# A change to a kernel

A Trainium2 kernel in raw Bass. Each change is traced through the code before it is run; then its result is given, and at the end why.

## The inputs

From the reference program:

~~~python
kernel_name = 'mk_flamingo_gated_d2_seqx_r8_74a391'
~~~

The reference program's inputs, by name, type and shape:

~~~text
x: float32 [8, 128, 128]
ctx_1024: float32 [8, 120, 128]
g_xattn: float32 [2]
g_ffn: float32 [2]
L0_xattn_ln_gamma: float32 [128]
L0_xattn_ln_beta: float32 [128]
L0_xattn_w_q: float32 [128, 1024]
L0_xattn_w_kv: float32 [128, 2048]
L0_xattn_w_out: float32 [1024, 128]
L0_xattn_b_out: float32 [128]
L0_xattn_gate: float32 [1]
L0_ffn_gate_w: float32 [128, 8]
L0_ffn_gate_b: float32 [8]
L0_ffn_w1: float32 [8, 128, 256]
L0_ffn_b1: float32 [8, 256]
L0_ffn_w2: float32 [8, 256, 128]
L0_ffn_b2: float32 [8, 128]
L1_xattn_Wq: float32 [128, 128]
L1_xattn_bq: float32 [128]
L1_xattn_Wk: float32 [128, 128]
L1_xattn_bk: float32 [128]
L1_xattn_Wv: float32 [128, 128]
L1_xattn_bv: float32 [128]
L1_ffn_Wr1: float32 [128, 32]
L1_ffn_br1: float32 [32]
L1_ffn_Wr2: float32 [32, 8]
L1_ffn_br2: float32 [8]
L1_ffn_Ws1: float32 [128, 512]
L1_ffn_bs1: float32 [512]
L1_ffn_Ws2: float32 [512, 128]
L1_ffn_bs2: float32 [128]
L1_ffn_We1: float32 [8, 128, 512]
L1_ffn_be1: float32 [8, 512]
L1_ffn_We2: float32 [8, 512, 128]
L1_ffn_be2: float32 [8, 128]
~~~

## The kernel

This version passes the check below. Parts that the changes do not touch are left out, as marked.

~~~python
import concourse.bass as bass
from concourse import mybir
from contextlib import ExitStack
F32 = mybir.dt.float32
F32R = mybir.dt.float32r
BF16 = mybir.dt.bfloat16
I32 = mybir.dt.int32
U32 = mybir.dt.uint32
ALU = mybir.AluOpType
ACT = mybir.ActivationFunctionType
AX = mybir.AxisListType.X
BANKS = 8
EPS = 1e-5
def flamingo_kernel(nc: bass.Bass, t, out: bass.AP):
    B, TOK, C = t["x"].shape
    SK = t["ctx_1024"].shape[1]
    INNER = t["L0_xattn_w_q"].shape[1]
    DH = 64
    H = INNER // DH
    CH = INNER // 128
    N = B * TOK
    HALF = N // 2
    HB = B // 2
    KHALF = HB * SK
    SCALE0 = float(DH) ** -0.5
    SCALE1 = float(C) ** -0.5
    E = t["L0_ffn_w1"].shape[0]
# ... lines 28 to 32 left out
    HG = 4
    GROUPS = H // HG
    STEPS = B * GROUPS
    TILES = 2 * HALF // 128 + E - 1
    TG = 4
    TGROUPS = -(-TILES // TG)
    SLOTS = TILES * 128
    PAGES = HALF // 128
    RING = 3
    CW = C + 2
    FREE = 1 + 2 * HALF
    def group_tiles(g):
        return range(TG * g, min(TG * (g + 1), TILES))
    LT, LPV, LY = 3, 4, 7
    X0, X0N = "x", "x normed"
    schedule = []
    def expert_units(p):
        return [(1, p, e) for e in range(E)]
    def route_items(n, p):
        return [("logits", n, p), ("top", n, p), ("hot", n, p), ("weights", n, p), ("wT", n, p), ("b2", n, p)]
    def tile_items(lag=2):
        for j in range(TILES + lag):
            if j < TILES:
                if j % TG == TG - 2 and j // TG + 1 < TGROUPS:
                    schedule.append(("gT", j // TG + 1))
                schedule.append(("upt", j))
            if j >= lag:
                schedule.append(("dnt", j - lag))
    def norm_items(n, p):
        return [("stats", n, p), ("xhat", n, p), ("xT", n, p)]
    AHEAD = 7
    ahead_of_tiles = [(3, 0, E)] + [(3, 0, e) for e in range(AHEAD)]
    behind_tiles = [(3, 1, E)] + [(3, 0, e) for e in range(AHEAD, E)]
    units = expert_units(0) + expert_units(1) + ahead_of_tiles + behind_tiles
    unit_at = {unit: u for u, unit in enumerate(units)}
    chunks_of = {1: HC0, 3: HC1}
    def add_units(mine, between):
        rest = list(between)
        def some():
            if rest:
                schedule.extend(rest.pop(0))
        for n, p, e in mine:
            u = unit_at[(n, p, e)]
            schedule.extend(("up", n, p, e, c) for c in range(chunks_of[n]))
            some()
            if u:
                schedule.append(("down", *units[u - 1]))
            some()
        return rest
    def parts_of(unit):
        return [("part", *unit, i) for i in range(HB)]
    def add_second_units(mine, between, last, into_last):
        rest = list(between)
        summed = []
        def some():
            if rest:
                schedule.extend(rest.pop(0))
        for unit in mine:
            schedule.extend(("up", *unit, c) for c in range(0, HC1 // 2))
            if last is not None and last[0] == 1:
                schedule.append(("down", *last))
                last = None
            schedule.extend(summed)
            some()
            schedule.extend(("up", *unit, c) for c in range(HC1 // 2, HC1))
            some()
            if last is not None:
                schedule.extend(parts_of(last)[0:HB // 2])
                some()
                schedule.extend(parts_of(last)[HB // 2:])
                some()
                summed = [("down", *last)]
            last = unit
        schedule.extend(parts_of(last)[0:HB // 2])
        schedule.extend(summed)
        schedule.extend(into_last)
        schedule.extend(parts_of(last)[HB // 2:])
        schedule.append(("down", *last))
        return rest
    def one_by_one(items):
        return [[item] for item in items]
    schedule += [("ctxT", 0), ("split", "w_v", 0), ("split", "w_v", 1), ("ctxT", 1)]
    schedule += [("v0", 0, 0), ("v0", 0, 1), ("stats", X0, 0), ("v0", 1, 0), ("v0", 1, 1)]
    schedule += [("split", "w_k", 0), ("xhat", X0, 0), ("stats", X0, 1), ("v0", 2, 0), ("v0", 2, 1)]
    schedule += [("stats", X0N, 0), ("split", "w_k", 1), ("xhat", X0, 1), ("v0", 3, 0), ("v0", 3, 1)]
    schedule += [("cols",), ("xhat", X0N, 0), ("stats", X0N, 1), ("v0", 4, 0), ("v0", 4, 1)]
    schedule += [("split", "w_q", 0), ("xhat", X0N, 1), ("split", "w_q", 1)]
    schedule += [("v0", b, p) for b in range(5, B) for p in range(2)]
    for c in range(CH):
        schedule += [("k0", c, p) for p in range(2)]
        schedule += {3: [("xT", 0, 0)], 4: [("xT", 0, 1)], 7: [("xbias", 0)]}.get(c, [])
    schedule += [("q0", c, 0) for c in range(CH)]
    late_queries = ((0, 1, 2, 3), (4, 5, 6, 7))
    for i, chunks in enumerate(late_queries):
        schedule.append(("attend", i))
        schedule += [("q0", c, 1) for c in chunks]
    first_done = HB * GROUPS - 1 + LY + 1
    early = first_done - 5
    ahead = {early: ("stats", 1, (0, HB // 2)), early + 1: ("xhat", 1, (0, HB // 2))}
    spaced = dict(zip((0, 1, 4, 7, 8, 9, 10, 12), [("stats", 1, (HB // 2, HB)), ("xhat", 1, (HB // 2, HB)),
                                                   ("xT", 1, 0), *route_items(1, 0)[:-1]]))
    tail = expert_units(0)[:3]
    for i in range(len(late_queries), STEPS + LY):
        schedule.append(("attend", i))
        if 4 <= i < 4 + 2 * E and i % 2 == 0:
            schedule.append(("split", "w1", (i - 4) // 2))
        if i in ahead:
            schedule.append(ahead[i])
        if i - first_done in spaced:
            schedule.append(spaced[i - first_done])
        if i in (STEPS, STEPS + 2, STEPS + 4):
            add_units([tail.pop(0)], [])
    n_tail = 3 - len(tail)
    def with_gaps(items, after):
        return [part for item in items for part in ([[item], []] if item[0] in after else [[item]])]
    attend1 = {p: with_gaps(norm_items(2, p) + [("q1", p), ("s1", p), ("s1exp", p), ("pT1", p), ("o1", p)], ("xhat",))
               for p in range(2)}
    into_ff1 = [[("stats", 3, 0)], [("xhat", 3, 0)], [], [], [("xT", 3, 0)], [("r1", 0)],
                [("xbias", 3, 0), ("logits", 3, 0), ("lexp", 3, 0)]]
    splits = [("split", "we1", i) for i in range(E + 1)]
    rest = add_units(expert_units(0)[n_tail:], [[("stats", 1, 1), ("b2", 1, 0)]] + one_by_one(
        [("xhat", 1, 1), ("k1", 0), ("xT", 1, 1), ("logits", 1, 1), ("top", 1, 1), ("v1", 0),
         ("hot", 1, 1), ("weights", 1, 1), ("k1", 1), ("v1", 1), ("wT", 1, 1), ("b2", 1, 1)]))
    chain = [[]] + attend1[0] + into_ff1
    chain = [(rest[k] if k < len(rest) else []) + items for k, items in enumerate(chain)]
    chain = [splits[k:k + 1] + items for k, items in enumerate(chain)]
    chain[0] = [("consts",)] + chain[0]
    rest = add_units(expert_units(1), chain)
    scatters = [("scatter", i) for i in range(HB)]
    rest = [[("stats", 2, 1)], sum(rest, []), [("xhat", 2, 1)], [("xT", 2, 1)], [("q1", 1)],
            [("s1", 1), ("s1exp", 1)], [("top", 3, 0), ("tau", 0)], [("hot", 3, 0), ("weights", 3, 0)], [("pT1", 1)],
            [("wT", 3, 0), ("o1", 1), ("stats", 3, 1)],
            [], [("xhat", 3, 1), ("b2", 3, 0)], [("xT", 3, 1)], [("r1", 1)],
            [("logits", 3, 1), ("lexp", 3, 1), ("xbias", 3, 1)], [("top", 3, 1), ("hot", 3, 1)], [],
            [("rank",), *scatters],
            [("tiles",)], [("pages",)], [("tau", 1)], [("weights", 3, 1)],
            [("wT", 3, 1), ("bias",)], [("b2", 3, 1)]]
    rest = add_second_units(ahead_of_tiles, rest, units[unit_at[ahead_of_tiles[0]] - 1], [("gT", 0)])
    for items in rest:
        schedule.extend(items)
    tile_items()
    add_second_units(behind_tiles, [], None, [])
    schedule.insert(-1, ("comb",))
    def by_scalar(item):
        return item[0] == "v0" or item[2] == 1 or (item[0] == "q0" and item[1] % 2 == 1)
    def part_key(item):
        _, n, p, e, i = item
        return ("down2" if (n, p, e) == units[-1] and i >= HB // 2 else "down", n, p, e)
    fill_at = {}
    fills_of_bank = [0] * BANKS
    def plan(key, bank):
        fill_at[key] = (bank, fills_of_bank[bank])
        fills_of_bank[bank] += 1
    FILLS = ("ctxT", "cols", "v0", "k0", "xT", "q0", "logits", "wT", "b2", "k1", "v1", "q1", "s1", "pT1", "o1",
             "r1", "up", "rank", "bias", "gT", "upt")
    S0_BANKS = (0, 1, 5, 7)
    turn = downs = 0
    step = -1
    for item in schedule:
        if item[0] in FILLS and 0 <= step < STEPS + LY - 1:
            spare = (4, 6) if item[0] == "q0" else (0, 1) if item[0] == "up" else (6,)
            plan(item, spare[turn % len(spare)])
            turn += 1
        elif item[0] in FILLS:
            plan(item, turn % 6)
            turn += 1
        elif item[0] == "dnt" or (item[0] == "down" and item[1] == 1):
            plan(item, 6 + downs % 2)
            downs += 1
        elif item[0] == "part" and (item[4] == 0 or item[1:] == (*units[-1], HB // 2)):
            plan(part_key(item), 6 + downs % 2)
            downs += 1
        elif item[0] == "attend":
            i = step = item[1]
            if i < STEPS and i % 2 == 0:
                plan(("s0", i), S0_BANKS[i % 4])
                plan(("s0", i + 1), S0_BANKS[i % 4 + 1])
            if 0 <= i - LT < STEPS:
                plan(("pT0", i - LT), 2 + i % 2)
            if 0 <= i - LPV < STEPS and (i - LPV) % 2:
                plan(("o0", i - LPV), 4)
            if 0 <= i - LY < STEPS and (i - LY) % GROUPS == GROUPS - 1:
                plan(("y0", (i - LY) // GROUPS), 6)
    with ExitStack() as ctx:
        def sb(name, shape, dt=F32):
            return ctx.enter_context(nc.sbuf_tensor(f"{name}_sb", shape, dt))
        def sem(name):
            return ctx.enter_context(nc.semaphore(name))
        bank = [ctx.enter_context(nc.psum_tensor(f"bank{i}", [128, 512], F32)) for i in range(BANKS)]
        bank_full = [sem(f"bank_full{i}") for i in range(BANKS)]
        bank_read = [sem(f"bank_read{i}") for i in range(BANKS)]
        def ps(key):
            return bank[fill_at[key][0]]
        def full(key):
            return bank_full[fill_at[key][0]]
        def read(key):
            return bank_read[fill_at[key][0]]
        def wait_full(eng, key):
            b, n = fill_at[key]
            eng.wait_ge(bank_full[b], n + 1)
        def wait_read(eng, key):
            b, n = fill_at[key]
            eng.wait_ge(bank_read[b], n + 1)
        def open_bank(eng, key):
            b, n = fill_at[key]
            if n:
                eng.wait_ge(bank_read[b], n)
            return bank[b]
# ... lines 241 to 243 left out
        xnT_hi, xnT_lo = sb("xnT_hi", [C, N], F32R), sb("xnT_lo", [C, N], F32R)
        xhat_wide = sb("xhat", [128, B, CW])
        xhat = xhat_wide[:, :, 0:C]
        xnT = sb("xnT", [C, N])
        w_q = sb("w_q", [C, INNER])
# ... lines 249 to 260 left out
        ROW_G = ROW_BS1 + HC1
        ROWS = ROW_G + 5
# ... lines 263 to 276 left out
        minus_half = sb("minus_half", [128, B])
        stats = sb("stats", [128, B, 6])
        mv = sb("mv", [128, B, 2])
        veps = sb("veps", [128, B])
        rstd = sb("rstd", [128, B])
        logits = sb("logits", [128, B, E])
        probs = sb("probs", [128, B, E])
        small = sb("small", [128, B])
        small2 = sb("small2", [128, B])
        psum1 = sb("psum1", [128, B])
        top = sb("top", [128, B, 8])
        top_at = sb("top_at", [128, B, 8], U32)
        top_atf = sb("top_atf", [128, B, 8])
# ... lines 290 to 292 left out
        with ExitStack() as turn1:
            def sb1(name, shape, dt=F32):
                return turn1.enter_context(nc.sbuf_tensor(f"{name}_sb", shape, dt))
# ... lines 296 to 301 left out
        hot = sb("hot", [128, 2, B, E])
# ... lines 303 to 348 left out
        comb_w = sb("comb_w", [128, HB, 2])
        hT = sb("hT", [128, 2, HC1, HALF])
        q1T = sb("q1T", [C, N])
        k1T = sb("k1T", [C, B * SK])
        v1 = sb("v1", [SK, B, C])
        r1T = sb("r1T", [R1, N])
        p1 = p0_ring[:].rearrange("p r h k -> p (r h) k")[:, 0:B, :]
        pT1 = w_out[0:SK]
        oT = w_kv[:, :].rearrange("p (r c q) -> p r c q", r=2, q=128)
        def w1_tile(j):
            per = E * HID0 // HID1
            if j < per:
                return w1[:].rearrange("p e h -> p (e h)")[:, HID1 * j:HID1 * (j + 1)]
            if j < 2 * per:
                return w2[:].rearrange("p e k c -> p (e k c)")[:, HID1 * (j - per):HID1 * (j - per + 1)]
            return w1_after[:, HID1 * (j - 2 * per):HID1 * (j - 2 * per + 1)]
        x_rows_wide = w_kv[:, 0:TILES * CW].rearrange("p (j c) -> p j c", c=CW)
        x_rows = x_rows_wide[:, :, 0:C]
        y_of = w_q[:, :].rearrange("p (k b c) -> p k b c", k=2, c=C)
        xsT = pT0_all[:].rearrange("p r h q -> p r (h q)")
        hT_t = p0_ring[:].rearrange("p r h k -> p (r h k)")[:, 0:RING * HC1 * 128] \
            .rearrange("p (r c q) -> p r c q", r=RING, q=128)
        xs_hbm = nc.dram_tensor("xs_hbm", (E * HALF + 128, CW), F32).ap()
        ys_hbm = nc.dram_tensor("ys_hbm", (FREE + SLOTS, C), F32).ap()
# ... lines 373 to 393 left out
        dve_chain = sem("dve_chain")
        pool_chain = sem("pool_chain")
        var_ready = sem("var_ready")
        rstd_ready = sem("rstd_ready")
        xhat_ready = sem("xhat_ready")
        probs_ready = sem("probs_ready")
        probs1_ready = sem("probs1_ready")
        bias1_ready = sem("bias1_ready")
        hi_ready = sem("hi_ready")
        lo_ready_dve = sem("lo_ready_dve")
        lo_ready_pool = sem("lo_ready_pool")
        x_split = sem("x_split")
        ctx_split = sem("ctx_split")
        x_ready = sem("x_ready")
        router_in = sem("router_in")
        router_exp = sem("router_exp")
        weights_ready = sem("weights_ready")
        stored = sem("stored")
        w1_landed = [sem(f"w1_landed{j}") for j in range(TILES)]
        xs_landed = [sem(f"xs_landed{j}") for j in range(TILES)]
        scattered = sem("scattered")
        gathered = [sem(f"gathered{i}") for i in range(HB)]
        tables_ready = sem("tables_ready")
        sel_ready = sem("sel_ready")
        tile_e_ready = sem("tile_e_ready")
        tile_e_map = sem("tile_e_map")
        tile_hot_ready = sem("tile_hot_ready")
        slots_ready = sem("slots_ready")
        targets_ready = sem("targets_ready")
        returned = sem("returned")
        def split_cols(name, i):
            width = HID0 if name == "w1" else 512
            return slice(width * i, width * (i + 1))
        def half_of(p):
            if isinstance(p, tuple):
                return slice(*p)
            return slice(HB * p, HB * (p + 1))
        def bcast_rows(src, rows):
            return src.rearrange("(a n) -> a n", a=1).partition_broadcast(rows)
        block = ctx.enter_context(nc.Block())
        LOAD_COUNT = {"cols": 8, "rows": 4, "gates": 3, "router": 5, "wqkv1": 3, "we1": 2, "we2": 2}
        def wait_loaded(eng, name):
            eng.wait_ge(loaded[name], 16 * LOAD_COUNT.get(name, 1))
        row = lambda v: v.rearrange("(a n) -> a n", a=1)
        @block.sync
        def _(sp):
            def load(dst, src, name):
                sp.dma_start(dst, src).then_inc(loaded[name], 16)
            load(ctx_tok[:, 0:HB], t["ctx_1024"][0:HB].rearrange("b s c -> s b c"), "ctx_0")
            load(w_kv[:, INNER:], t["L0_xattn_w_kv"][:, INNER:], "w_v")
# ... lines 444 to 446 left out
            load(w_q[:], t["L0_xattn_w_q"], "w_q")
            sp.wait_ge(zeroed, 1)
            load(col_rows[ROW_B1:ROW_BE1, :], t["L0_ffn_b1"].rearrange("e (k p) -> (e k) p", p=128), "cols")
            load(col_rows[ROW_BE1:ROW_BS1, :], t["L1_ffn_be1"].rearrange("e (k p) -> (e k) p", p=128), "cols")
# ... lines 451 to 465 left out
            load(xs_hbm.rearrange("(j s) c -> s j c", s=64),
                 zero_rows.unsqueeze(1).broadcast_to([64, E * HALF // 64 + 2, CW]), "xs_clear")
            wait_full(sp, ("s0", STEPS - 1))
            wait_full(sp, ("o0", STEPS - 1))
            load(we1[:, 0, :], t["L1_ffn_Ws1"], "we1")
            load(we1[:, 1:], t["L1_ffn_We1"].rearrange("e c h -> c e h"), "we1")
            load(be1[:], t["L1_ffn_be1"], "be1")
            e_regs = [ctx.enter_context(sp.register(f"w1_of_tile{j}")) for j in range(TILES)]
            page_regs = [ctx.enter_context(sp.register(f"page_of_tile{j}")) for j in range(TILES)]
            sp.wait_ge(tile_e_ready, 1)
            sp.reg_load(e_regs, tile_e[0:1, :])
            sp.reg_load(page_regs, page_of[0:1, :])
            wait_read(sp, ("down", 1, 1, E - 1))
            def load_w1(js):
                for j in js:
                    e = sp.snap(e_regs[j], min_val=0, max_val=E - 1)
                    sp.dma_start(w1_tile(j), t["L1_ffn_We1"][bass.ds(e, 1), :, :].rearrange("a c h -> (a c) h")) \
                        .then_inc(w1_landed[j], 16)
            load_w1(range(0, TG))
            sp.wait_ge(scattered, 16 * 2 * HB)
            pages = xs_hbm.rearrange("(j s) c -> j s c", s=128)
            for g in range(TGROUPS):
                for j in group_tiles(g):
                    page = sp.snap(page_regs[j], min_val=0, max_val=E * PAGES)
                    sp.dma_start(x_rows_wide[:, j, :], pages[bass.ds(page, 1), :, :].rearrange("a s c -> (a s) c")) \
                        .then_inc(xs_landed[j], 16)
                load_w1(range(TG * (g + 1), min(TG * (g + 2), TILES)))
            sp.wait_ge(returned, 16 * TILES)
            for i in range(HB):
                for k in range(2):
                    at = HALF * k + 1 + 128 * i
                    sp.dma_start(y_of[:, k, i, :], ys_hbm[at:at + 128, :]).then_inc(gathered[i], 16)
            for i, b in enumerate([*range(HB, B), *range(0, HB, 2)]):
                sp.wait_ge(x_ready, i + 1 if b >= HB else HB + b + 1)
                sp.dma_start(out[b], x[:, b, :]).then_inc(stored, 16)
            sp.wait_ge(stored, 16 * B)
        @block.gpsimd
        def _(pool):
            nc.gpsimd.memset(col_rows_all[:], 0.0).then_inc(zeroed, 1)
            nc.gpsimd.memset(ident[:], 0.0).then_inc(pool_chain, 1)
            pool.wait_ge(pool_chain, 1)
            nc.gpsimd.affine_select(out=ident[:], in_=ident[:], compare_op=ALU.not_equal, fill=1.0,
                                    base=0, pattern=[[-1, 128]], channel_multiplier=1).then_inc(ident_ready, 1)
            nc.gpsimd.memset(minus_half[:], -0.5).then_inc(consts_ready, 1)
            for e in range(E):
                nc.gpsimd.memset(iota_e[:, e:e + 1], float(e)).then_inc(consts_ready, 1)
            pool.wait_ge(consts_ready, E + 1)
            def load(dst, src, name):
                pool.dma_start(dst, src).then_inc(loaded[name], 16)
            late = [
                (bv_row[:], bcast_rows(t["L1_xattn_bv"], SK), "rows"),
                (bs2_row[:], bcast_rows(t["L1_ffn_bs2"], 128), "rows"),
                (gate_b_row[:], bcast_rows(t["L0_ffn_gate_b"], 128), "rows"),
# ... lines 519 to 527 left out
            ]
            norms = splits = 0
            for item in schedule:
                if item[0] == "split":
                    splits += 1
                    if item[1] != "w_v":
                        raw, hi, lo = parts[item[1]]
                        at = split_cols(*item[1:])
                        pool.wait_ge(hi_ready, splits)
                        nc.gpsimd.tensor_tensor(lo[:, at], raw[:, at], hi[:, at].bitcast(F32), ALU.subtract) \
                            .then_inc(lo_ready_pool, 1)
                    if item == ("split", "w_q", 1):
                        for load_args in late[:4]:
                            load(*load_args)
                elif item[0] == "attend" and 0 <= item[1] - 1 < STEPS:
# ... lines 543 to 546 left out
                    if 8 <= j < len(late) + 4:
                        load(*late[j - 4])
                elif item[0] == "consts":
                    wait_full(pool, ("s0", STEPS - 1))
                    wait_full(pool, ("o0", STEPS - 1))
# ... lines 552 to 570 left out
                elif item[0] == "scatter":
                    i = item[1]
                    if i == 0:
                        pool.wait_ge(slots_ready, 1)
                        pool.wait_ge(loaded["xs_clear"], 16)
                    else:
                        pool.wait_ge(scattered, 16 * 2 * i)
                    for k in range(2):
# ... lines 579 to 582 left out
                elif item[0] == "dnt":
# ... lines 584 to 586 left out
                    pool.indirect_dma_start(
                        out=ys_hbm, out_offset=bass.IndirectOffsetOnAxis(
                            ap=targets[:, j:j + 1].bitcast(U32), axis=0),
                        in_=x_rows[:, j, :], in_offset=None).then_inc(returned, 16)
# ... lines 591 to 598 left out
        def _(act):
            def copy_out(key, dst, src):
                wait_full(act, key)
                nc.scalar.copy(dst, src).then_inc(read(key), 1)
            shifted = biases1 = 0
            gates_done = False
            for item in schedule:
                kind = item[0]
                if kind == "split":
# ... lines 608 to 610 left out
                    wait_loaded(act, name)
                    nc.scalar.copy(hi[:, at], raw[:, at]).then_inc(hi_ready, 1)
                elif kind == "v0":
                    _, b, p = item
# ... lines 615 to 622 left out
                elif kind == "q0" and by_scalar(item):
                    _, c, p = item
                    wait_full(act, item)
                    nc.scalar.mul(qT[:, c, HALF * p:HALF * (p + 1)], ps(item)[:, :], SCALE0).then_inc(read(item), 1)
                elif kind == "attend":
                    i = item[1]
# ... lines 629 to 653 left out
                elif (kind == "logits" and item[1] == 1) or kind == "lexp":
                    bs = half_of(item[2])
                    shifted += 1
                    act.wait_ge(router_in, shifted)
                    nc.scalar.activation(probs[:, bs], logits[:, bs], ACT.Exp).then_inc(router_exp, 1)
                elif kind == "tau":
                    bs = half_of(item[1])
# ... lines 661 to 663 left out
                elif kind == "s1exp":
# ... lines 665 to 668 left out
                    for i, b in enumerate(range(HB * p, HB * (p + 1))):
                        nc.scalar.activation(p1[:, b, :], ps(key)[:, SK * i:SK * (i + 1)], ACT.Exp,
                                             bias=small[:, b:b + 1], accum_out=psum1[:, b:b + 1]) \
                            .then_inc(read(key) if i == HB - 1 else probs1_ready, 1)
                elif kind == "up":
                    _, n, p, e, c = item
                    u = unit_at[(n, p, e)]
                    if u >= 2:
                        wait_full(act, ("down", *units[u - 2]))
                    wait_full(act, item)
                    if n == 1:
# ... lines 680 to 695 left out
            for b in range(1, HB, 2):
                act.wait_ge(x_ready, HB + b + 1)
                act.dma_start(out[b], x[:, b, :]).then_inc(stored, 16)
        @block.vector
        def _(dve):
            chain = [0]
            def link(ins):
                chain[0] += 1
                ins.then_inc(dve_chain, 1)
                dve.wait_ge(dve_chain, chain[0])
            def copy_out(key, dst, src):
                wait_full(dve, key)
                nc.vector.tensor_copy(dst, src).then_inc(read(key), 1)
            def split_two(raw, hi, lo, signal):
                link(nc.vector.tensor_copy(hi, raw))
                nc.vector.tensor_tensor(lo, raw, hi.bitcast(F32), ALU.subtract).then_inc(signal, 1)
# ... lines 712 to 750 left out
            for item in schedule:
# ... lines 752 to 759 left out
                elif kind == "split":
                    splits += 1
                    if item[1] == "w_v":
                        raw, hi, lo = parts[item[1]]
                        at = split_cols(*item[1:])
                        dve.wait_ge(hi_ready, splits)
                        nc.vector.tensor_tensor(lo[:, at], raw[:, at], hi[:, at].bitcast(F32), ALU.subtract) \
                            .then_inc(lo_ready_dve, 1)
# ... lines 768 to 826 left out
                elif kind == "logits":
# ... lines 828 to 831 left out
                    wait_full(dve, item)
                    nc.vector.tensor_tensor(logits[:, bs], lg, bias, ALU.add).then_inc(read(item), 1)
                    wait_read(dve, item)
                    link(nc.vector.tensor_reduce(small[:, bs], logits[:, bs], AX, ALU.max))
# ... lines 836 to 856 left out
                elif kind == "hot":
# ... lines 858 to 860 left out
                    for k in range(2):
                        last = nc.vector.tensor_tensor(
                            hot[:, k, bs], top_atf[:, bs, k:k + 1].broadcast_to([128, HB, E]),
                            iota_e[:].unsqueeze(1).broadcast_to([128, HB, E]), ALU.is_equal)
                    link(last)
                    if n == 3 and p == 1:
                        dve.wait_ge(tables_ready, 2 + TILES + PAGES + 1 + HB + 1)
                        link(nc.vector.tensor_scalar(xhat_wide[:, bs, C + 1], top_atf[:, bs, 1], 1.0, None, ALU.add))
                        nc.vector.tensor_tensor(sel[:, 0:HB, :], hot[:, 0, bs], hot[:, 1, bs], ALU.add) \
                            .then_inc(sel_ready, 1)
                elif kind == "weights":
                    _, n, p = item
                    bs = half_of(p)
                    gate = tanhs[:, 2:3] if n == 1 else tanhs[:, 3:4]
                    if n == 3:
                        exps += 1
# ... lines 877 to 880 left out
                        if p == 1:
                            nc.vector.tensor_scalar(comb_w[:], topw[:, bs, :], gate, None, ALU.mult)
                    tw = topw if n == 3 else top
                    for k in range(2):
                        last = nc.vector.tensor_tensor(hotw[:, k], hot[:, k, bs],
                                                       tw[:, bs, k:k + 1].broadcast_to([128, HB, E]), ALU.mult)
                    link(last)
# ... lines 888 to 891 left out
                elif kind == "rank":
                    wait_full(dve, item)
                    link(nc.vector.scalar_tensor_tensor(
                        out=slot_of[:], in0=iota_e[:].unsqueeze(1).broadcast_to([128, HB, E]), scalar=float(HALF),
                        in1=ps(item)[:, 0:HB * E].rearrange("p (b e) -> p b e", e=E), op0=ALU.mult, op1=ALU.add))
                    for k in range(2):
                        last = nc.vector.tensor_tensor(slot_k[:, k], hot[:, k, HB:B], slot_of[:], ALU.mult)
                    link(last)
                    link(nc.vector.tensor_reduce(slot_f[:], slot_k[:], AX, ALU.add))
# ... lines 901 to 932 left out
                    copy_out(item, bias_t[:].rearrange("p c j -> p (c j)"), ps(item)[:, 0:HC1 * TILES])
                elif kind == "gT":
                    g = item[1]
                    js = group_tiles(g)
                    if g >= 2:
                        wait_full(dve, ("upt", group_tiles(g - 2).stop - 1))
                    copy_out(item, xsT[:, g % 2, 0:128 * len(js)], ps(item)[:, 0:128 * len(js)])
                    at = slice(js.start, js.stop)
                    for j in js:
                        dve.wait_ge(xs_landed[j], 16)
                    nc.vector.scalar_tensor_tensor(out=pad_f[:, at], in0=x_rows_wide[:, at, C], scalar=0.0,
                                                   in1=free_row[:, at], op0=ALU.is_equal, op1=ALU.mult)
                    link(nc.vector.scalar_tensor_tensor(out=second[:, at], in0=x_rows_wide[:, at, C + 1], scalar=-1.0,
                                                        in1=tile_ef[:, at], op0=ALU.add, op1=ALU.is_equal))
                    link(nc.vector.scalar_tensor_tensor(out=target_f[:, at], in0=second[:, at], scalar=float(HALF),
                                                        in1=x_rows_wide[:, at, C], op0=ALU.mult, op1=ALU.add))
                    nc.vector.tensor_tensor(targets[:, at], target_f[:, at], pad_f[:, at], ALU.add) \
                        .then_inc(targets_ready, 1)
                elif kind == "dnt":
                    copy_out(item, x_rows[:, item[1], :], ps(item)[:, 0:C])
                elif kind == "comb":
                    for i in range(HB):
                        b = HB + i
                        dve.wait_ge(gathered[i], 16 * 2)
                        for k in range(2):
                            last = nc.vector.scalar_tensor_tensor(out=x[:, b, :], in0=y_of[:, k, i, :],
                                                                  scalar=comb_w[:, i, k:k + 1], in1=x[:, b, :],
                                                                  op0=ALU.mult, op1=ALU.add)
                            if k == 0:
                                link(last)
                        last.then_inc(x_ready, 1)
                elif kind == "wT":
                    p = item[2]
                    copy_out(item, wtsT[:, HALF * p:HALF * (p + 1)], ps(item)[0:E, :])
                elif kind == "b2":
                    xs = x[:, half_of(item[2]), :].rearrange("p b c -> p (b c)")
                    wait_full(dve, item)
                    nc.vector.tensor_tensor(xs, ps(item)[:, :], xs, ALU.add).then_inc(read(item), 1)
                    wait_read(dve, item)
                elif kind == "k1":
                    p = item[1]
                    wait_full(dve, item)
                    nc.vector.tensor_scalar(k1T[:, KHALF * p:KHALF * (p + 1)], ps(item)[:, 0:KHALF],
                                            cols[:, BK:BK + 1], None, ALU.add).then_inc(read(item), 1)
                elif kind == "v1":
                    wait_full(dve, item)
                    nc.vector.tensor_tensor(v1[:, half_of(item[1]), :],
                                            ps(item)[0:SK, :].rearrange("p (b c) -> p b c", c=C),
                                            bv_row[:].unsqueeze(1).broadcast_to([SK, HB, C]), ALU.add) \
                        .then_inc(read(item), 1)
                elif kind == "q1":
                    p = item[1]
                    wait_full(dve, item)
                    nc.vector.tensor_scalar(q1T[:, HALF * p:HALF * (p + 1)], ps(item)[:, :],
                                            cols[:, BQ:BQ + 1], SCALE1, ALU.add, ALU.mult).then_inc(read(item), 1)
                elif kind == "pT1":
                    copy_out(item, pT1[:, half_of(item[1]), :],
                             ps(item)[0:SK, :].rearrange("p (b q) -> p b q", q=128))
                elif kind == "r1":
                    p = item[1]
                    wait_full(dve, item)
                    nc.vector.tensor_scalar(r1T[:, HALF * p:HALF * (p + 1)], ps(item)[0:R1, :],
                                            cols[0:R1, BR1:BR1 + 1], 0.0, ALU.add, ALU.max).then_inc(read(item), 1)
                elif kind == "s1":
# ... lines 997 to 999 left out
                    nc.vector.tensor_reduce(small[:, bs], s, AX, ALU.max, negate=True).then_inc(bias1_ready, 1)
                elif kind == "o1":
                    bs = half_of(item[1])
                    probs1 += HB - 1
                    dve.wait_ge(probs1_ready, probs1)
                    wait_read(dve, ("s1", item[1]))
                    link(nc.vector.reciprocal(small[:, bs], psum1[:, bs]))
                    link(nc.vector.tensor_scalar(small[:, bs], small[:, bs], tanhs[:, 1:2], None, ALU.mult))
                    wait_full(dve, item)
                    for i, b in enumerate(range(bs.start, bs.stop)):
                        last = nc.vector.scalar_tensor_tensor(out=x[:, b, :], in0=ps(item)[:, C * i:C * (i + 1)],
                                                              scalar=small[:, b:b + 1], in1=x[:, b, :],
                                                              op0=ALU.mult, op1=ALU.add)
                    last.then_inc(read(item), 1)
                    wait_read(dve, item)
                elif kind == "down":
                    _, n, p, e = item
                    wait_full(dve, item)
                    for i, b in enumerate(range(HB * p, HB * (p + 1))):
                        key = part_key(("part", n, p, e, i)) if n == 3 else item
                        if key != item and i == HB // 2:
                            wait_full(dve, key)
                        w = wts[:, b, e:e + 1] if e < E else tanhs[:, 3:4]
                        last = nc.vector.scalar_tensor_tensor(out=x[:, b, :], in0=ps(key)[:, C * i:C * (i + 1)],
                                                              scalar=w, in1=x[:, b, :], op0=ALU.mult, op1=ALU.add)
                        if item[1:] == units[-1]:
                            last.then_inc(x_ready, 1)
                    if item[1:] != units[-1]:
                        last.then_inc(read(item), 1)
                        wait_read(dve, item)
        @block.tensor
        def _(pe):
            def attend(i):
                if i < STEPS and i % 2 == 0:
                    b, g = i // GROUPS, i % GROUPS
                    dst = [open_bank(pe, ("s0", i)), open_bank(pe, ("s0", i + 1))]
                    for j in range(HG):
                        c = (g // 2) * HG + j
                        if b % HB == 0:
                            wait_read(pe, ("q0", c, b // HB))
                            wait_read(pe, ("k0", c, b // HB))
                        for odd in range(2):
                            r0 = DH * odd
                            last = nc.tensor.matmul(dst[odd][:, SK * j:SK * (j + 1)],
                                                    qT[r0:r0 + DH, c, 128 * b:128 * (b + 1)],
                                                    kT[r0:r0 + DH, c, SK * b:SK * (b + 1)], start=True, stop=True)
                            if j == HG - 1:
                                last.then_inc(full(("s0", i + odd)), 1)
                m = i - LT
# ... lines 1049 to 1085 left out
            def first(name):
                if name not in seen:
                    seen.add(name)
                    wait_loaded(pe, name)
            def product(dst, lhsT, rhs, cols_l, cols_r):
                (lh, ll), (rh, rl) = lhsT, rhs
                nc.tensor.matmul(dst, lh[:, cols_l], rl[:, cols_r], start=True, stop=False)
                nc.tensor.matmul(dst, lh[:, cols_l], rh[:, cols_r], start=False, stop=False)
                return nc.tensor.matmul(dst, ll[:, cols_l], rh[:, cols_r], start=False, stop=True)
# ... lines 1095 to 1100 left out
            for item in schedule:
                kind = item[0]
                key = item
                if kind == "attend":
                    attend(item[1])
                    continue
                if kind == "xhat" and item[1] != X0:
                    xhats += 1
                if kind == "part":
                    _, n, p, e, i = item
                    key = part_key(item)
                    if i == 0 or (i == HB // 2 and key[0] == "down2"):
                        open_bank(pe, key)
                        first("we2")
# ... lines 1115 to 1165 left out
                elif kind == "logits":
                    _, n, p = item
                    first("router")
                    wait_read(pe, ("xT", n, p) if n == 1 else ("r1", p))
                    src, w = (xnT, gate_w) if n == 1 else (r1T, wr2)
                    for i in range(HB):
# ... lines 1172 to 1180 left out
                elif kind == "b2":
                    _, n, p = item
                    wait_read(pe, ("wT", n, p))
                    for i in range(HB):
                        b = HB * p + i
# ... lines 1186 to 1198 left out
                elif kind == "q1":
                    p = item[1]
                    wait_read(pe, ("xT", 2, p))
                    last = nc.tensor.matmul(dst[:, :], wqkv1[:, 0, :], xnT[:, HALF * p:HALF * (p + 1)],
                                            start=True, stop=True)
                elif kind == "s1":
                    p = item[1]
                    wait_read(pe, ("q1", p))
                    wait_read(pe, ("k1", p))
                    for i in range(HB):
                        b = HB * p + i
# ... lines 1210 to 1220 left out
                elif kind == "o1":
                    p = item[1]
                    wait_read(pe, ("pT1", p))
                    wait_read(pe, ("v1", p))
                    for i in range(HB):
                        b = HB * p + i
                        last = nc.tensor.matmul(dst[:, C * i:C * (i + 1)], pT1[:, b, :], v1[:, b, :],
                                                start=True, stop=True)
                elif kind == "r1":
                    p = item[1]
                    first("router")
                    wait_read(pe, ("xT", 3, p))
                    last = nc.tensor.matmul(dst[0:R1, :], wr1[:], xnT[:, HALF * p:HALF * (p + 1)],
                                            start=True, stop=True)
# ... lines 1235 to 1296 left out
_OUT = ((8, 128, 128), "float32")
def kernel(**inputs):
# ... lines 1299 to 1304 left out
    for name, value in inputs.items():
        a = _np.ascontiguousarray(value)
        arrays[f"in_{name}"] = a
        tensors[name] = nc.dram_tensor(f"in_{name}", a.shape, _mybir.dt.from_np(a.dtype),
                                       kind="ExternalInput").ap()
    out = nc.dram_tensor("out_0", _OUT[0], _mybir.dt.from_np(_np.dtype(_OUT[1])), kind="ExternalOutput").ap()
# ... lines 1311 to 1314 left out
~~~

## The check

Each version is built for the chip and then run in the instruction-level simulator with its race detector on. The run must end, and the outputs must be finite and agree with the reference within bounds. A version can fail by a data race, a semaphore race, a deadlock, NaN or inf, wrong values, a read of memory that it has not written, or a refusal by the build. The simulator fills memory that was never written with NaN and refuses most reads of bytes that still belong to an earlier tile.

## Change 1, to the kernel above

~~~diff
--- before.py
+++ after.py
@@ -129,8 +129,8 @@
     first_done = HB * GROUPS - 1 + LY + 1
     early = first_done - 5
     ahead = {early: ("stats", 1, (0, HB // 2)), early + 1: ("xhat", 1, (0, HB // 2))}
-    spaced = dict(zip((0, 1, 4, 7, 8, 9, 10, 12), [("stats", 1, (HB // 2, HB)), ("xhat", 1, (HB // 2, HB)),
-                                                   ("xT", 1, 0), *route_items(1, 0)[:-1]]))
+    spaced = {0: [("stats", 1, (HB // 2, HB))], 1: [("xhat", 1, (HB // 2, HB))], 4: [("xT", 1, 0)],
+              6: [("logits", 1, 0)], 9: [("top", 1, 0)], 10: [("hot", 1, 0), ("weights", 1, 0)], 12: [("wT", 1, 0)]}
     tail = expert_units(0)[:3]
     for i in range(len(late_queries), STEPS + LY):
         schedule.append(("attend", i))
@@ -139,7 +139,7 @@
         if i in ahead:
             schedule.append(ahead[i])
         if i - first_done in spaced:
-            schedule.append(spaced[i - first_done])
+            schedule.extend(spaced[i - first_done])
         if i in (STEPS, STEPS + 2, STEPS + 4):
             add_units([tail.pop(0)], [])
     n_tail = 3 - len(tail)
@@ -151,18 +151,19 @@
                 [("xbias", 3, 0), ("logits", 3, 0), ("lexp", 3, 0)]]
     splits = [("split", "we1", i) for i in range(E + 1)]
     rest = add_units(expert_units(0)[n_tail:], [[("stats", 1, 1), ("b2", 1, 0)]] + one_by_one(
-        [("xhat", 1, 1), ("k1", 0), ("xT", 1, 1), ("logits", 1, 1), ("top", 1, 1), ("v1", 0),
-         ("hot", 1, 1), ("weights", 1, 1), ("k1", 1), ("v1", 1), ("wT", 1, 1), ("b2", 1, 1)]))
-    chain = [[]] + attend1[0] + into_ff1
+        [("xhat", 1, 1), ("k1", 0), ("xT", 1, 1)]) + [[item, split] for item, split in zip(
+            [("logits", 1, 1), ("top", 1, 1), ("v1", 0), ("hot", 1, 1), ("weights", 1, 1), ("k1", 1)], splits)]
+        + one_by_one([("v1", 1), ("wT", 1, 1), ("b2", 1, 1)]))
+    chain = [[("consts",)]] + attend1[0] + into_ff1
     chain = [(rest[k] if k < len(rest) else []) + items for k, items in enumerate(chain)]
-    chain = [splits[k:k + 1] + items for k, items in enumerate(chain)]
-    chain[0] = [("consts",)] + chain[0]
+    for k, split in zip((6, 8, 13), splits[6:]):
+        chain[k] = chain[k] + [split]
     rest = add_units(expert_units(1), chain)
     scatters = [("scatter", i) for i in range(HB)]
     rest = [[("stats", 2, 1)], sum(rest, []), [("xhat", 2, 1)], [("xT", 2, 1)], [("q1", 1)],
             [("s1", 1), ("s1exp", 1)], [("top", 3, 0), ("tau", 0)], [("hot", 3, 0), ("weights", 3, 0)], [("pT1", 1)],
-            [("wT", 3, 0), ("o1", 1), ("stats", 3, 1)],
-            [], [("xhat", 3, 1), ("b2", 3, 0)], [("xT", 3, 1)], [("r1", 1)],
+            [("o1", 1), ("stats", 3, 1)],
+            [("wT", 3, 0)], [("xhat", 3, 1), ("b2", 3, 0)], [("xT", 3, 1)], [("r1", 1)],
             [("logits", 3, 1), ("lexp", 3, 1), ("xbias", 3, 1)], [("top", 3, 1), ("hot", 3, 1)], [],
             [("rank",), *scatters],
             [("tiles",)], [("pages",)], [("tau", 1)], [("weights", 3, 1)],
@@ -172,7 +173,8 @@
         schedule.extend(items)
     tile_items()
     add_second_units(behind_tiles, [], None, [])
-    schedule.insert(-1, ("comb",))
+    summed = schedule.index(("down", *units[-2]))
+    schedule.insert(summed, ("comb",))
     def by_scalar(item):
         return item[0] == "v0" or item[2] == 1 or (item[0] == "q0" and item[1] % 2 == 1)
     def part_key(item):
@@ -200,7 +202,8 @@
             plan(item, 6 + downs % 2)
             downs += 1
         elif item[0] == "part" and (item[4] == 0 or item[1:] == (*units[-1], HB // 2)):
-            plan(part_key(item), 6 + downs % 2)
+            key = part_key(item)
+            plan(key, turn % 6 if key[0] == "down2" else 6 + downs % 2)
             downs += 1
         elif item[0] == "attend":
             i = step = item[1]
@@ -412,7 +415,7 @@
         w1_landed = [sem(f"w1_landed{j}") for j in range(TILES)]
         xs_landed = [sem(f"xs_landed{j}") for j in range(TILES)]
         scattered = sem("scattered")
-        gathered = [sem(f"gathered{i}") for i in range(HB)]
+        gathered = sem("gathered")
         tables_ready = sem("tables_ready")
         sel_ready = sem("sel_ready")
         tile_e_ready = sem("tile_e_ready")
@@ -491,10 +494,10 @@
                         .then_inc(xs_landed[j], 16)
                 load_w1(range(TG * (g + 1), min(TG * (g + 2), TILES)))
             sp.wait_ge(returned, 16 * TILES)
-            for i in range(HB):
-                for k in range(2):
-                    at = HALF * k + 1 + 128 * i
-                    sp.dma_start(y_of[:, k, i, :], ys_hbm[at:at + 128, :]).then_inc(gathered[i], 16)
+            for k in range(2):
+                at = HALF * k + 1
+                sp.dma_start(y_of[:, k], ys_hbm[at:at + HALF, :].rearrange("(i p) c -> p i c", p=128)) \
+                    .then_inc(gathered, 16)
             for i, b in enumerate([*range(HB, B), *range(0, HB, 2)]):
                 sp.wait_ge(x_ready, i + 1 if b >= HB else HB + b + 1)
                 sp.dma_start(out[b], x[:, b, :]).then_inc(stored, 16)
@@ -951,16 +954,16 @@
                 elif kind == "dnt":
                     copy_out(item, x_rows[:, item[1], :], ps(item)[:, 0:C])
                 elif kind == "comb":
+                    dve.wait_ge(gathered, 16 * 2)
                     for i in range(HB):
                         b = HB + i
-                        dve.wait_ge(gathered[i], 16 * 2)
                         for k in range(2):
                             last = nc.vector.scalar_tensor_tensor(out=x[:, b, :], in0=y_of[:, k, i, :],
                                                                   scalar=comb_w[:, i, k:k + 1], in1=x[:, b, :],
                                                                   op0=ALU.mult, op1=ALU.add)
                             if k == 0:
                                 link(last)
-                        last.then_inc(x_ready, 1)
+                    link(last)
                 elif kind == "wT":
                     p = item[2]
                     copy_out(item, wtsT[:, HALF * p:HALF * (p + 1)], ps(item)[0:E, :])
@@ -1022,9 +1025,9 @@
                         w = wts[:, b, e:e + 1] if e < E else tanhs[:, 3:4]
                         last = nc.vector.scalar_tensor_tensor(out=x[:, b, :], in0=ps(key)[:, C * i:C * (i + 1)],
                                                               scalar=w, in1=x[:, b, :], op0=ALU.mult, op1=ALU.add)
-                        if item[1:] == units[-1]:
+                        if item[1:] in units[-2:]:
                             last.then_inc(x_ready, 1)
-                    if item[1:] != units[-1]:
+                    if item[1:] not in units[-2:]:
                         last.then_inc(read(item), 1)
                         wait_read(dve, item)
         @block.tensor
~~~

### Trace

1. The hunks in order.
 - `spaced` becomes a dict of lists. logits(1,0) moves from offset 7 to 6, top from 8 to 9, hot from 9 to 10 beside weights, and wT stays at 12.
 - `append` becomes `extend`.
 - `("split","we1",0..5)` moves into the first expert phase, and splits 6..8 go to chain slots 6, 8 and 13. `consts` stays in chain slot 0.
 - wT(3,0) moves one slot later.
 - `comb` is inserted before `("down", *units[-2])`.
 - The "down2" fill takes bank `turn % 6`.
 - `gathered` becomes one semaphore fed by two larger DMAs.
 - `comb` ends in `link(last)`. The last two downs increment `x_ready`, and neither increments `bank_read`.

2. Sizes. The output is (8,128,128), so B=8, HB=4, C=128 and HALF=512. The late query chunks 0..7 give CH=8, H=16 and GROUPS=4, so STEPS=32. Then `first_done` = 15+7+1 = 23. With AHEAD=7, E is taken as 8. `units[-2]` is (3,1,8) and `units[-1]` is (3,0,7).

3. Offsets. Step 23 holds stats, 24 xhat, 27 xT, 29 logits, 32 top, 33 hot and weights, 35 wT. Does any item come before its producer? The order xT, logits, top, hot, weights, wT holds. down(1,0,0) is added at step 34 by `add_units` and reads `wts`, which weights(1,0) at step 33 has written. The two items at step 33 are ordered by `link(last)` after the hot loop.

4. Bank 6 during attention. y0 fills come at i with (i-7)%4==3, so at 26, 30 and 34. logits(1,0) now fills bank 6 after attend(29) and before attend(30)'s y0. `plan` walks the same schedule as the engines, so the fill numbers follow the new order. The logits consumer, DVE `wait_full(dve, item)` then `.then_inc(read(item), 1)`, sits in the same item. The parts of attend that open and read y0 are left out. xT at 27 already stands in the gap between the y0 fills of 26 and 30, and no printed line makes logits wait on a later item.

5. `small` is written by logits at 29 and may be read by top at 32, with attends 30 to 32 between. The printed users of `small` (logits, s1, s1exp, o1) include none in those steps. The attend body on DVE is left out. Previously attend(31) stood between the two items as well, so only attends 30 and 32 are newly between them.

6. First expert phase. `tail` gives away 3 units, so 5 remain with 10 calls of `some()`. The list holds 1+3+6+3 = 13 slots, as before, so 3 are left: v1(1), wT(1,1), b2(1,1). The six zipped items take splits 0..5. The chain has 1+9+7 = 17 slots, so indices 6, 8 and 13 exist. 8 units pop 16 slots, and all nine splits come before `ahead_of_tiles`.

7. Does the pool's `lo` write of an early we1 split lose the waits at `consts` (`wait_full(pool, ("s0", STEPS - 1))` and the o0 one)? The pool now reaches the split first. It waits `pool.wait_ge(hi_ready, splits)`. ACT increments that after `wait_loaded(act, name)`, and SP issues the we1 load only after its own `wait_full` on s0 and o0. The same two conditions therefore hold transitively. Pool and DVE count splits in schedule order, and ACT increments `hi_ready` in the same order, so the `hi_ready` numbers agree.

8. Could the hi or lo storage of we1 overlap something that k1 or v1 still reads? Their allocation is left out, so this stays open. The earlier position was already inside the second expert phase with w1 and w2 live, which excludes those buffers. Operands of v1(0), k1(1), v1(1) and the remaining (1,0) units are among what the printed lines cannot exclude.

9. wT(3,0) now follows o1(1) and stats(3,1). PE b2(3,0) has `wait_read(pe, ("wT", n, p))` and comes one slot later, so the order holds. weights(3,1), the next write of `wts`, is many slots later.

10. End of schedule. `add_second_units(behind_tiles, [], None, [])` emits the ups of (3,1,8) and of (3,0,7), parts 0..3 of (3,1,8), parts 0,1 of (3,0,7), down(3,1,8), parts 2,3, down(3,0,7). `comb` lands just before down(3,1,8), after all dnt items.

11. Can the earlier `comb` deadlock? It waits for `gathered`, hence SP's `returned` at 16*TILES, hence the pool scatters, DVE's dnt copies and gT targets. All of these precede it in DVE order. PE's parts of (3,0,7) open the other bank of 6/7, whose previous read is from a dnt already copied. No dependency runs back through `comb`.

12. down(3,1,8) gives no `bank_read`. Who would miss it? Earlier, down2 was two `downs` later and so reused that very bank. Now down2 takes `turn % 6`, in 0..5. No fill of bank 6 or 7 is planned after ("down",3,0,7), so `open_bank` never needs the missing count. Could down2 wait on a count that never arrives? The previous fill of its bank is an up chunk. The ACT copy lines for up are partly left out, but every reused up bank already depends on their read increments. No FILLS item follows, so leaving `turn` unchanged harms nothing.

13. DVE on down2: at i==2, `wait_full(dve, key)` uses the bank and number from `fill_at`. ACT's read of the earlier up chunk is closed by `open_bank(pe, key)` before PE writes, so no two engines share that bank at once.

14. Gather DMAs. `y_of[:, k]` is [128,4,128]. The source rows HALF*k+1 to HALF*k+512, split `(i p) c -> p i c`, are also [128,4,128]. Row 1+512k+128i+p goes to partition p, block i, as in the old slices. The last row read is 1024, inside FREE=1025. On the SBUF side only dim 0 steps partitions.

15. Sharing `gathered`: the Trainium skill's DMA page warns that two DMAs in flight on one semaphore make intermediate counts meaningless. DVE waits for 32, the full total of both, so all data has landed.

16. x hazards. In `comb`, k=0 is linked before k=1 of the same block. The Vector page warns that a same-engine read-after-write needs a semaphore. The final `link(last)` waits on the last k=1 write, and the in-order engine finished the earlier ones by then. down(3,1,8) then reads x[4..7] safely. The previous writer of x[4..7], b2(3,1), ends in `wait_read`. x[0..3], used by down(3,0,7), was last written by down(3,0,6), which still waits.

17. `x_ready`: down(3,1,8) gives 1..4 for b=4..7 and down(3,0,7) gives 5..8 for b=0..3. SP waits i+1 for b=4..7 and HB+b+1 for b=0,2, and ACT waits 6 and 8 for b=1,3. Every increment comes from DVE in order, and no x block is written after its increment.

18. Weighing: the riskiest new access is the early we1 split into storage whose placement is hidden; for the attention phase it is closed by `wait_loaded(act, name)` behind SP's s0/o0 waits. The missing bank read is closed by moving down2 out of banks 6/7. No printed line fails, so a pass is expected, with the remaining risk a data race from a hidden alias.

Verdict before the run: it passes the check (chance of passing: 84 in 100).

### Result

The version passed the check. It also gave the right result on a Trainium2 chip.

## Why change 1 passed

A near version failed with a data race:

~~~text
RaceCondition: Single-core race (core 0)
WRITE(x_sb) without proper synchronization with prior op READ(x_sb) that updates stored to 16, but this WRITE only waited on stored >= 0. The prior op is SDMA packets on HWDGE queue of SP (qSPDynamicHW) engines 0,1,2,3,4,5,6,7,8,9,10,11,12,13,14,15 (#59 on engine 0).
Prior Instruction I-301 :  SP DMACopy wait:S[x_ready]>=1 out=[dt.float32@out_0_set+65536:[[128, 128], [1, 128]]] in=[dt.float32@x_sb_set+512:[[1024, 128], [1, 128]]] queue=qSPDynamicHW mode=Copy oob_is_err=True cce_op=AluOpType.bypass single_packet=False ant_dge_precooked=True  update:S[stored]+=16
[cut]
~~~

From that version to this one:

~~~diff
--- before.py
+++ after.py
@@ -964,5 +964,5 @@
                             if k == 0:
                                 link(last)
-                        last.then_inc(x_ready, 1)
+                    link(last)
                 elif kind == "wT":
                     p = item[2]
@@ -1026,7 +1026,7 @@
                         last = nc.vector.scalar_tensor_tensor(out=x[:, b, :], in0=ps(key)[:, C * i:C * (i + 1)],
                                                               scalar=w, in1=x[:, b, :], op0=ALU.mult, op1=ALU.add)
-                        if item[1:] == units[-1]:
+                        if item[1:] in units[-2:]:
                             last.then_inc(x_ready, 1)
-                    if item[1:] != units[-1]:
+                    if item[1:] not in units[-2:]:
                         last.then_inc(read(item), 1)
                         wait_read(dve, item)
~~~

The change moves `comb` ahead of `("down", *units[-2])`, so `comb` is no longer the last writer of x[4..7]. down(3,1,8) still adds the shared expert into those blocks. SP stores them after `sp.wait_ge(x_ready, i + 1 if b >= HB else HB + b + 1)`, so the count must come from that later down. The new test `if item[1:] in units[-2:]` does this: down(3,1,8) gives 1..4 for b=4..7 and down(3,0,7) gives 5..8 for b=0..3. In `comb`, `link(last)` orders its sums before the next in-place add.

The near version kept `last.then_inc(x_ready, 1)` in `comb` and counted only `units[-1]` in the downs. Its total was still 8, but values 1..4 came one write too early. The message shows this: I-301 waits `S[x_ready]>=1` and reads `x_sb_set+512`, which is block 4 (4*128), into `out_0_set+65536`, which is out[4] (4*128*128). The part of the message shown does not name the instruction of the racing WRITE(x_sb), but after `comb` has released block 4 the schedule leaves only one writer of it, DVE's add in down(3,1,8), and the message says that the write had waited only on `stored >= 0`. The deciding rule is the race message's: a write must be ordered after the earlier DMA's read. The write order comes from the code.

The trace in hindsight. Steps 16 and 17 decided it: the linked last sum of `comb`, then `x_ready` 1..4 and 5..8 with "no x block is written after its increment". Step 18 ranks the early we1 split and the missing bank read as the main risks; the near version shows that the place of the `x_ready` increment was the sharpest one, and step 17 had closed it. Step 12 takes the previous fill of down2's bank to be an up chunk, though HC1 is not printed. Steps 4, 5 and 8 rest on left-out lines of attend and of the allocations. The simulator pass settles those doubts for the checker's run, and the separate chip run gave the right result.

To carry over. When an accumulation is moved ahead of another update of the same buffer, check that the semaphore releasing the store is incremented only once the new last writer has completed; an unchanged total count does not show it.
